# A change to a kernel

A Trainium2 kernel in Tile. Each change is traced through the code before it is run; then its result is given, and at the end why.

## The inputs

From the reference program:

~~~python
kernel_name = 'mk_perceiver_d2_seqx_r4_4dc64f'
~~~

The reference program's inputs, by name, type and shape:

~~~text
x: float32 [16, 64, 256]
ctx_1024: float32 [16, 1601, 256]
L0_xattn_Wq: float32 [256, 256]
L0_xattn_bq: float32 [256]
L0_xattn_Wk: float32 [256, 256]
L0_xattn_bk: float32 [256]
L0_xattn_Wv: float32 [256, 256]
L0_xattn_bv: float32 [256]
L0_attn_in_proj_w: float32 [1024, 256]
L0_attn_in_proj_b: float32 [1024]
L0_attn_conv_w: float32 [512, 1, 4]
L0_attn_conv_b: float32 [512]
L0_attn_x_proj_w: float32 [48, 512]
L0_attn_dt_proj_w: float32 [512, 16]
L0_attn_dt_proj_b: float32 [512]
L0_attn_A_log: float32 [512, 16]
L0_attn_D_param: float32 [512]
L0_attn_out_proj_w: float32 [256, 512]
L0_attn_out_proj_b: float32 [256]
L0_ffn_W_fc: float32 [1024, 256]
L0_ffn_W_proj: float32 [256, 1024]
L1_xattn_Wq: float32 [256, 256]
L1_xattn_bq: float32 [256]
L1_xattn_Wk: float32 [256, 256]
L1_xattn_bk: float32 [256]
L1_xattn_Wv: float32 [256, 256]
L1_xattn_bv: float32 [256]
L1_xattn_Wo: float32 [256, 256]
L1_xattn_bo: float32 [256]
L1_attn_Wq: float32 [256, 256]
L1_attn_bq: float32 [256]
L1_attn_Wk: float32 [256, 256]
L1_attn_bk: float32 [256]
L1_attn_Wv: float32 [256, 256]
L1_attn_bv: float32 [256]
L1_attn_Wo: float32 [256, 256]
L1_attn_bo: float32 [256]
L1_attn_Wtq: float32 [2, 256]
L1_attn_btq: float32 [2]
L1_attn_Wfq: float32 [256, 2]
L1_attn_bfq: float32 [256]
L1_ffn_gate_w: float32 [256, 8]
L1_ffn_gate_b: float32 [8]
L1_ffn_w1: float32 [8, 256, 256]
L1_ffn_b1: float32 [8, 256]
L1_ffn_w2: float32 [8, 256, 256]
L1_ffn_b2: float32 [8, 256]
~~~

## The kernel

This version passes the check below. Parts that the changes do not touch are left out, as marked.

~~~python
import math
from contextlib import ExitStack
import numpy as np
import concourse.bass as bass
import concourse.tile as tile
from concourse import mybir
from concourse.masks import make_identity
from concourse._compat import with_exitstack
F32 = mybir.dt.float32
BF16 = mybir.dt.bfloat16
I32 = mybir.dt.int32
AF = mybir.ActivationFunctionType
ALU = mybir.AluOpType
AX = mybir.AxisListType
PSUM = bass.MemoryType.PSUM
P = 128
B, L, D = 16, 64, 256
NT = B * L
KC = D // P
NQ = B // 4
LK = 1601
NKB = LK // P
KTAIL = LK - NKB * P
KCHUNKS = ((0, 4), (4, 7), (7, 10), (10, 13))
DIN = 512
NE = DIN // P
DST = 16
DTR = 16
DCONV = 4
DFF = 1024
NF = DFF // P
H, DH = 16, 16
NX = 8
EPS = 1e-5
NEG = -3.0e38
RSQRT_SEED = float(0x5F3759DF)
CX_BUFS, CT_BUFS = 10, 7
ON_CHIP = ((0, 1), (), (), ())
SPIKES_AT = (
    float.fromhex("0x1.f41c24p-3"),
    float.fromhex("0x1.db1abcp-2"),
    float.fromhex("0x1.5f53c4p-1"),
    float.fromhex("0x1.cfda18p-1"),
    float.fromhex("0x1.157f9cp+0"),
)
LOG1P_ROOTS = (
    (2.32173898, 0.65758749),
    (1.42477506, 1.64383487),
    (0.08227071, 1.80487547),
    (-1.00935637, 1.05171244),
)
LOG1P_K = 0.0052319779695178285 ** 0.125
class Group:
    def __init__(self, xs, q0, nq):
        self.q0, self.tiles = q0, xs[q0 : q0 + nq]
        self.nt = 2 * nq
        self.nb = 2 * self.nt
        self.t = self.nb * L
        self.b0 = 4 * q0
    def x(self, i):
        return self.tiles[i // 2][:, i % 2, :]
    def x2(self, i):
        return self.tiles[i // 2]
@with_exitstack
def kernel_body(ctx: ExitStack, tc: tile.TileContext, a: dict, out: bass.AP):
    nc = tc.nc
    cpool = ctx.enter_context(tc.tile_pool(name="const", bufs=1))
    ln_pool = {}
    stp = ctx.enter_context(tc.tile_pool(name="stat", bufs=4))
    drp = ctx.enter_context(
        tc.tile_pool(name="dram", bufs=2, space=bass.MemoryType.DRAM)
    )
    psm = ctx.enter_context(tc.tile_pool(name="psm", bufs=2, space=PSUM))
    class Lane:
        def __init__(self, name, banks, pool, bufs):
            self.name, self.banks, self.pool, self.bufs = name, banks, pool, bufs
            self.turn = 0
        def mm(self, shape=(P, 512)):
            self.turn = (self.turn + 1) % len(self.banks)
            tag = self.banks[self.turn]
            return psm.tile(
                list(shape), F32, tag=tag, name="mm", bufs=1 if tag in "eg" else 2
            )
        def t2(self, shape=(P, 512), dt=F32):
            return self.pool.tile(
                list(shape), dt, tag="t2" + self.name, name="t2", bufs=self.bufs
            )
        def small(self, shape, tag, dt=F32):
            return stp.tile(list(shape), dt, tag=self.name + tag, name=tag, bufs=2)
    lane = [None]
    def mm(shape=(P, 512)):
        return lane[0].mm(shape)
    def t2(shape=(P, 512)):
        return lane[0].t2(shape)
    def small(shape, tag, dt=F32):
        return lane[0].small(shape, tag, dt)
    def behind(ins, first):
        tc.add_manual_dep(
            ins.ins, first.ins.name,
            mybir.DependencyInfo(
                mybir.DependencyClass.NoSync, mybir.DependencyReason.DATA
            ),
            reason="issue order",
        )
    last_load = [None]
    def dma(out, in_):
        ins = nc.sync.dma_start(out=out, in_=in_)
        if last_load[0] is not None:
            behind(ins, last_load[0])
        last_load[0] = ins
    ident = cpool.tile([P, P], F32, name="ident")
    make_identity(nc, ident)
    identb = cpool.tile([P, P], BF16, name="identb")
    nc.vector.tensor_copy(identb, ident)
    eye64 = cpool.tile([P, L], F32, name="eye64")
    nc.vector.tensor_add(eye64, ident[:, 0:L], ident[:, L:P])
    halves = cpool.tile([P, P], F32, name="halves")
    nc.gpsimd.memset(halves, 0.0)
    nc.gpsimd.memset(halves[0:L, 0:L], 1.0)
    nc.gpsimd.memset(halves[L:P, L:P], 1.0)
    causal = cpool.tile([P, L], F32, name="causal")
# ... lines 122 to 132 left out
    cneg = cpool.tile([P, 8, L], BF16, name="cneg")
    nc.vector.tensor_scalar(
        cneg, causal.unsqueeze(1).to_broadcast([P, 8, L]), -1.0, -NEG, ALU.add, ALU.mult
    )
    hsel = cpool.tile([P, 4], F32, name="hsel")
    nc.vector.tensor_reduce(
        hsel,
        ident.rearrange("p (q s d) -> p s q d", s=4, d=DH),
        AX.XY,
        ALU.add,
    )
    edesc = cpool.tile([P, NX], F32, name="edesc")
    for e in range(NX):
        nc.gpsimd.memset(edesc[:, e : e + 1], float(NX - e))
    lpb = cpool.tile([P, len(LOG1P_ROOTS)], F32, name="lpb")
    for k, (re, _) in enumerate(LOG1P_ROOTS):
        nc.gpsimd.memset(lpb[:, k : k + 1], -LOG1P_K * re)
    xs = [cpool.tile([P, 2, D], F32, name=f"x{q}") for q in range(NQ)]
    def load_x(q):
        dma(out=xs[q], in_=a["x"].rearrange("(q i p) d -> q p i d", q=NQ, p=P)[q])
    def load(pool, name, shape, src):
        t = pool.tile(shape, F32, name=name)
        dma(out=t, in_=src)
        return t
    def load_w(pool, name):
        rows, cols = a[name].shape
        return load(
            pool, name, [P, rows // P, cols], a[name].rearrange("(c p) n -> p c n", p=P)
        )
    def load_row(pool, name):
        n = a[name].shape[0]
        return load(pool, name, [P, n], a[name].partition_broadcast(P))
    turn = [0]
    def evac(dst, src):
        turn[0] = (turn[0] + 1) % 3
        if turn[0] < 2:
            nc.scalar.copy(dst, src)
        else:
            nc.vector.tensor_copy(dst, src)
    def rsqrt(v, shape, tag):
        t = small(shape, tag + "i", I32)
        y = small(shape, tag + "y")
        w = small(shape, tag + "w")
        nc.vector.tensor_scalar(t, v.bitcast(I32), 1, None, ALU.logical_shift_right)
        nc.vector.tensor_scalar(y.bitcast(I32), t, -1.0, RSQRT_SEED, ALU.mult, ALU.add)
        for _ in range(3):
            nc.vector.scalar_tensor_tensor(w, y, -0.5, y, ALU.mult, ALU.mult)
            nc.vector.tensor_mul(w, w, v)
            nc.vector.scalar_tensor_tensor(y, w, 1.5, y, ALU.add, ALU.mult)
        return y
    def ht_tile(g, name):
        k = lane[0].name
        return ln_pool[k].tile(
            [P, KC, g.t], F32, tag=f"hT{k}", name=name, bufs=2
        )
    def layernorm(g):
        h = ln_pool[lane[0].name].tile(
# ... lines 190 to 197 left out
        ve = small([P, g.nt], "ve")
        nc.vector.tensor_scalar(ve, mv[:, :, 1], EPS, None, ALU.add)
        rstd = rsqrt(ve, [P, g.nt], "ln")
        for i in range(g.nt):
            nc.vector.tensor_scalar(
                h[:, i, :], g.x(i), mv[:, i, 0:1], rstd[:, i : i + 1],
                ALU.subtract, ALU.mult,
            )
        for c0 in range(0, KC, 4 // g.nt):
            nk = 4 // g.nt
            pt = mm()
            for c in range(nk):
                for j in range(g.nt):
                    k = c * g.nt + j
                    nc.tensor.transpose(
                        pt[:, k * P : (k + 1) * P],
                        h[:, j, (c0 + c) * P : (c0 + c + 1) * P],
                        ident,
                    )
            evac(hT[:, c0 : c0 + nk, :].rearrange("p c t -> p (c t)"), pt)
        return h, hT
    def add_row(g, row):
        for t in g.tiles:
            nc.gpsimd.tensor_add(t, t, rows(row, 2))
    def proj_T(w, src, oc, ps=None, first=None):
        nk = w.shape[1]
        if ps is None:
            ps = mm([P, src.shape[-1]])
        for kc in range(nk):
            ins = nc.tensor.matmul(
                ps, w[:, kc, oc * P : (oc + 1) * P], src[:, kc, :],
                start=(kc == 0), stop=(kc == nk - 1),
            )
            if first is not None:
                behind(ins, first)
        return ps
    def proj_tok(srcT, w, i):
        nk = w.shape[1]
        ps = mm([P, 2, D])
        for j in range(2):
            for kc in range(nk):
# ... lines 239 to 244 left out
                )
        return ps
    def rows(t, n):
        return t.unsqueeze(1).to_broadcast([P, n, t.shape[-1]])
    blocks = [(j, P if j < NKB else KTAIL) for j in range(NKB + 1)]
    def l0_cross_weights(wp):
        w = {}
        w["wqT"] = load_w(wp, "L0_xattn_WqT")
        w["wkT"] = load_w(wp, "L0_xattn_WkT")
        w["bq"] = load(wp, "L0_xattn_bq", [P, KC], a["L0_xattn_bq"])
        w["bk"] = load(wp, "L0_xattn_bk", [P, KC], a["L0_xattn_bk"])
        w["wv"] = load_w(wp, "L0_xattn_Wv")
        w["bv"] = load_row(wp, "L0_xattn_bv")
        return w
    def l0_cross_prep(wp, w):
        w["qk"] = wp.tile([P, KC, D], F32, name="wqk")
        for c in range(KC):
            ps = mm([P, D])
            for o in range(KC):
# ... lines 264 to 266 left out
                )
            evac(w["qk"][:, c, :], ps)
        ps = mm([P, 5])
        for c in range(KC):
# ... lines 271 to 282 left out
            nc.tensor.matmul(
                ps[:, 4:5], w["bq"][:, o : o + 1].to_broadcast([P, P]),
                w["bk"][:, o : o + 1], start=(o == 0), stop=(o == KC - 1),
            )
        w["qkb"] = wp.tile([P, 5], F32, name="qkb")
        nc.vector.tensor_copy(w["qkb"], ps)
    def l0_cross(g, w, cp, wide, on_chip):
        h, hT = layernorm(g)
        add_row(g, w["bv"])
        qkT = ht_tile(g, "qkT")
        ps = mm([P, KC, g.t])
        for c in range(KC):
            proj_T(w["qk"], hT, c, ps[:, c, :])
            nc.scalar.activation(
                qkT[:, c, :], ps[:, c, :], AF.Identity, bias=w["qkb"][:, c : c + 1]
            )
        ps = mm([P, g.nt])
        for i in range(g.nt):
            for kc in range(KC):
                nc.tensor.matmul(
                    ps[:, i : i + 1], hT[:, kc, i * P : (i + 1) * P],
                    w["qkb"][:, 2 + kc : 3 + kc],
                    start=(kc == 0), stop=(kc == KC - 1),
                )
        qb = small([P, g.nt], "qb")
        nc.vector.tensor_scalar(qb, ps, w["qkb"][:, 4:5], None, ALU.add)
        scale = 1.0 / math.sqrt(D)
        state = {}
        def scores(i, q):
            pair = [2 * i, 2 * i + 1]
            j0, j1 = KCHUNKS[q]
            wd = sum(n for _, n in blocks[j0:j1])
            nat, ctr = [], []
            for b in pair:
                if i not in on_chip:
                    t = cp.tile([P, KC, 512], F32, tag="cT", name="cT", bufs=CT_BUFS)
                    dma(
                        out=t[:, :, :wd],
                        in_=a["ctxT"][g.b0 + b].rearrange("(c p) k -> p c k", p=P)[
                            :, :, j0 * P : j0 * P + wd
                        ],
                    )
                    ctr.append(t)
            for b in pair:
                c = cp.tile([P, 4, D], F32, tag="cx", name="cx", bufs=CX_BUFS)
                jf = min(j1, NKB)
                dma(
                    out=c[:, 0 : jf - j0, :],
                    in_=a["ctx"][g.b0 + b, 0 : NKB * P, :].rearrange(
                        "(p j) d -> p j d", j=NKB
                    )[:, j0:jf, :],
                )
                if j1 > NKB:
                    dma(
                        out=c[:KTAIL, NKB - j0, :], in_=a["ctx"][g.b0 + b, NKB * P :, :]
                    )
                nat.append(c)
            if i in on_chip:
                for r in range(2):
                    t = cp.tile([P, KC, 512], F32, tag="cT", name="cT", bufs=CT_BUFS)
                    for kc in range(KC):
                        pt = psm.tile([P, 512], F32, tag="ht", name="ct")
                        for j, n in blocks[j0:j1]:
                            o = (j - j0) * P
                            nc.tensor.transpose(
                                pt[:, o : o + n],
                                nat[r][:n, j - j0, kc * P : (kc + 1) * P],
                                ident[:n, :n],
                            )
                        evac(t[:, kc, :wd], pt[:, :wd])
                    ctr.append(t)
            s_ps = mm()
            for kc in range(KC):
                for r, b in enumerate(pair):
                    nc.tensor.matmul(
                        s_ps[r * L : (r + 1) * L, :wd],
                        qkT[:, kc, b * L : (b + 1) * L],
                        ctr[r][:, kc, :wd],
                        start=(kc == 0), stop=(kc == KC - 1),
                    )
            mx = small([P, 1], "xmx")
            nc.vector.tensor_reduce(mx, s_ps[:, :wd], AX.X, ALU.max)
            if q > 0:
                nc.vector.tensor_max(mx, mx, state[i, "mx"])
            nb = small([P, 1], "xnb")
            nc.vector.scalar_tensor_tensor(
                nb, mx, qb[:, i : i + 1], qb[:, i : i + 1], ALU.add, ALU.subtract
            )
            nc.vector.tensor_scalar(nb, nb, -scale, None, ALU.mult)
            ssum = small([P, 1], "xsum")
            pr = wide.tile([P, 512], F32, tag="pr", name="pr", bufs=3)
            nc.scalar.activation(
                pr[:, :wd], s_ps[:, :wd], AF.Exp, bias=nb, scale=scale, accum_out=ssum
            )
            shrink = None
            if q > 0:
                shrink = small([P, 1], "xshr")
                nc.vector.tensor_sub(shrink, nb, state[i, "nb"])
                nc.scalar.activation(shrink, shrink, AF.Exp)
                nc.vector.scalar_tensor_tensor(
                    ssum, state[i, "sum"], shrink, ssum, ALU.mult, ALU.add
                )
            state[i, "mx"], state[i, "nb"], state[i, "sum"] = mx, nb, ssum
            return nat, pr, shrink
        def values(i, q, nat, pr, shrink):
            j0, j1 = KCHUNKS[q]
            pt = mm([P, 4, P])
            for j, n in blocks[j0:j1]:
                o = (j - j0) * P
                nc.tensor.transpose(pt[:n, j - j0, :], pr[:, o : o + n], ident)
            prT = wide.tile([P, 4, P], F32, tag="prT", name="prT", bufs=2)
            jf = min(j1, NKB)
            evac(prT[:, 0 : jf - j0, :], pt[:, 0 : jf - j0, :])
            if j1 > NKB:
                nc.scalar.copy(prT[:KTAIL, NKB - j0, :], pt[:KTAIL, NKB - j0, :])
            o_ps = mm([P, D])
            for j, n in blocks[j0:j1]:
                for r in range(2):
                    nc.tensor.matmul(
                        o_ps[r * L : (r + 1) * L, :],
                        prT[:n, j - j0, r * L : (r + 1) * L],
                        nat[r][:n, j - j0, :],
                        start=(j == j0), stop=(j == j1 - 1),
                    )
            if q == 0:
                state[i, "acc"] = wide.tile([P, D], F32, tag="acc", name="acc", bufs=2)
                nc.scalar.copy(state[i, "acc"], o_ps)
            else:
                acc = state[i, "acc"]
                nc.vector.scalar_tensor_tensor(acc, acc, shrink, o_ps, ALU.mult, ALU.add)
            if q == len(KCHUNKS) - 1:
                rs = small([P, 1], "xrs")
                nc.vector.reciprocal(rs, state[i, "sum"])
                nc.vector.tensor_scalar(acc, acc, rs, None, ALU.mult)
                t_ps = mm([P, KC, P])
                for kc in range(KC):
                    nc.tensor.transpose(
                        t_ps[:, kc, :], acc[:, kc * P : (kc + 1) * P], ident
                    )
                oT = t2([P, KC, P])
                evac(oT, t_ps)
                f_ps = mm([P, D])
                for kc in range(KC):
                    nc.tensor.matmul(
                        f_ps, oT[:, kc, :], w["wv"][:, kc, :],
                        start=(kc == 0), stop=(kc == KC - 1),
                    )
                nc.vector.tensor_add(g.x(i), g.x(i), f_ps)
        steps = [(i, q) for i in range(g.nt) for q in range(len(KCHUNKS))]
        ready = scores(*steps[0])
        for k, step in enumerate(steps):
            coming = scores(*steps[k + 1]) if k + 1 < len(steps) else None
            values(*step, *ready)
            ready = coming
    def l0_ssm_weights(wp):
        n = "L0_attn_"
        w = {}
        w["in_w"] = load_w(wp, n + "in_proj_wT")
        w["in_b"] = load(wp, "in_b", [P, 2 * NE], a[n + "in_proj_b"])
        w["conv_w"] = load(wp, "conv_w", [P, NE, DCONV], a[n + "conv_w"])
        w["conv_b"] = load(wp, "conv_b", [P, NE], a[n + "conv_b"])
        w["xp_w"] = load_w(wp, n + "x_proj_wT")
        w["dt_w"] = load(wp, "dt_w", [DTR, DIN], a[n + "dt_proj_wT"])
        w["dt_b"] = load(wp, "dt_b", [P, NE], a[n + "dt_proj_b"])
        w["A_log"] = load(wp, "A_log", [P, NE, DST], a[n + "A_log"])
        w["D"] = load(wp, "D", [P, NE], a[n + "D_param"])
        w["out_w"] = load_w(wp, n + "out_proj_wT")
        w["out_b"] = load_row(wp, n + "out_proj_b")
        return w
    def l0_ssm_prep(wp, w):
        w["am"] = wp.tile([P, NE, DST], F32, name="am")
        nc.scalar.activation(w["am"], w["A_log"], AF.Exp)
        nc.vector.tensor_scalar(w["am"], w["am"], -1.0, None, ALU.mult)
        for k in ("conv_w", "conv_b"):
            nc.vector.tensor_scalar(w[k], w[k], 0.5, None, ALU.mult)
        w["res_b"] = wp.tile([P, NE], F32, name="res_b")
        nc.vector.tensor_scalar(w["res_b"], w["in_b"][:, NE:], 0.5, None, ALU.mult)
        w["xpad"] = []
        for k in range(2):
            xp = wp.tile([P, 4, L + DCONV - 1], F32, name=f"xpad{k}")
            nc.gpsimd.memset(xp[:, :, 0 : DCONV - 1], 0.0)
            w["xpad"].append(xp)
    def l0_ssm_front(g, w, sp):
        h, hT = layernorm(g)
        add_row(g, w["out_b"])
        st = {"hT": hT}
        u = sp.tile([P, NE, g.t], F32, tag="u", name="u", bufs=2)
        delta = sp.tile([P, NE, g.t], F32, tag="delta", name="delta", bufs=2)
        yk = sp.tile([P, g.nt, DIN], F32, tag="yk", name="yk", bufs=2)
        st |= {"u": u, "delta": delta, "yk": yk}
        for c0 in range(0, NE, 2):
            ps = mm([P, 2, g.t])
            cv = t2([P, 2, g.nb, L])
            for k in range(2):
                c = c0 + k
                proj_T(w["in_w"], hT, c, ps[:, k, :])
                xp = w["xpad"][k]
                nc.scalar.activation(
                    xp[:, :, DCONV - 1 :], ps[:, k, :].rearrange("p (b l) -> p b l", l=L),
                    AF.Identity, bias=w["in_b"][:, c : c + 1],
                )
                nc.vector.tensor_scalar(
                    cv[:, k], xp[:, :, 0:L], w["conv_w"][:, c, 0:1],
                    w["conv_b"][:, c : c + 1], ALU.mult, ALU.add,
                )
                for j in range(1, DCONV):
                    nc.vector.scalar_tensor_tensor(
                        cv[:, k], xp[:, :, j : j + L], w["conv_w"][:, c, j : j + 1],
                        cv[:, k], ALU.mult, ALU.add,
                    )
            cvf = cv.rearrange("p c b l -> p c (b l)")
            th = t2([P, 2, g.t])
            nc.scalar.activation(th, cvf, AF.Tanh)
            nc.vector.scalar_tensor_tensor(
                u[:, c0 : c0 + 2, :], th, 1.0, cvf, ALU.add, ALU.mult
            )
        ps = mm([P, g.t])
        for kc in range(NE):
# ... lines 501 to 504 left out
        dbl = sp.tile([96, g.t], F32, tag="dbl", name="dbl", bufs=2)
        nc.scalar.copy(dbl, ps[0:96, :])
        b_rows = drp.tile([DST, g.t], F32, tag="b_rows", name="b_rows")
        nc.sync.dma_start(out=b_rows, in_=dbl[32 : 32 + DST, :])
        ct_ps = mm([P, g.nt, DST])
        for i in range(g.nt):
            nc.tensor.transpose(
                ct_ps[:, i, :], dbl[64 : 64 + DST, i * P : (i + 1) * P],
                ident[64 : 64 + DST, 64 : 64 + DST],
            )
        ct = sp.tile([P, g.nt, DST], F32, tag="ct", name="ct", bufs=2)
        nc.vector.tensor_copy(ct, ct_ps)
        st |= {"b_rows": b_rows, "ct": ct}
        for c0 in range(0, NE, 2):
            ps = mm([P, 2, g.t])
            rl, e = t2([P, 2, g.t]), t2([P, 2, g.t])
            for k in range(2):
                c = c0 + k
# ... lines 523 to 525 left out
                )
                bias = w["dt_b"][:, c : c + 1]
                nc.scalar.activation(rl[:, k, :], ps[:, k, :], AF.Relu, bias=bias)
                nc.scalar.activation(e[:, k, :], ps[:, k, :], AF.Abs, bias=bias)
            nc.scalar.activation(e, e, AF.Exp, scale=-1.0)
            acc = delta[:, c0 : c0 + 2, :]
            for k, (_, im) in enumerate(LOG1P_ROOTS):
                s = t2([P, 2, g.t])
                nc.scalar.activation(
                    s, e, AF.Square, scale=LOG1P_K, bias=lpb[:, k : k + 1]
                )
                nc.vector.scalar_tensor_tensor(
                    acc, s, (LOG1P_K * im) ** 2, acc if k else e, ALU.add, ALU.mult
                )
            nc.gpsimd.tensor_add(acc, acc, rl)
            ud = t2([P, 2, g.t])
            pt = mm([P, g.nt, 2, P])
            for k in range(2):
                c = c0 + k
                nc.scalar.activation(
                    ud[:, k, :], u[:, c, :], AF.Identity, scale=w["D"][:, c : c + 1]
                )
                for i in range(g.nt):
                    nc.tensor.transpose(
                        pt[:, i, k, :], ud[:, k, i * P : (i + 1) * P], ident
                    )
            nc.scalar.copy(
                yk[:, :, c0 * P : (c0 + 2) * P], pt.rearrange("p i k d -> p i (k d)")
            )
            nc.gpsimd.tensor_mul(u[:, c0 : c0 + 2, :], u[:, c0 : c0 + 2, :], acc)
        return st
    def l0_ssm_scan(g, w, sp, st):
        u, delta, yk, ct = st["u"], st["delta"], st["yk"], st["ct"]
        da_t = [psm.tile([P, 2, g.nb, L], F32, tag="da", name="da") for _ in range(2)]
        for t in da_t:
            nc.vector.memset(t[:, :, :, 0:1], 0.0)
        for n in range(DST):
            if n % 2 == 0:
                bn = sp.tile([P, 2, g.t], F32, tag="bn", name="bn", bufs=3)
# ... lines 565 to 568 left out
            for c0 in range(0, NE, 2):
                da = da_t[c0 // 2]
                for k in range(2):
                    nc.scalar.activation(
                        da[:, k, :, 1:],
                        delta[:, c0 + k, :].rearrange("p (b l) -> p b l", l=L)[:, :, 1:],
                        AF.Exp, scale=w["am"][:, c0 + k, n : n + 1],
                    )
                db = sp.tile([P, 2, g.t], F32, tag="db", name="db", bufs=3)
# ... lines 578 to 581 left out
                hc = sp.tile([P, 2, g.t], F32, tag="hs", name="hs", bufs=5)
                nc.vector.tensor_tensor_scan(
                    hc.rearrange("p c t -> p (c t)"), da.rearrange("p c b l -> p (c b l)"),
                    db.rearrange("p c t -> p (c t)"), 0.0, ALU.mult, ALU.add,
                )
                hs.append(hc)
            for i in range(g.nt):
                pt = psm.tile([P, NE, P], F32, tag="ht", name="ht")
                for c in range(NE):
                    tr = nc.tensor.transpose(
                        pt[:, c, :], hs[c // 2][:, c % 2, i * P : (i + 1) * P], ident
                    )
                nc.vector.scalar_tensor_tensor(
# ... lines 595 to 622 left out
    def l0_ffn(g, w, gp):
        h, hT = layernorm(g)
        f = gp.tile([P, NF, g.t], F32, tag="big" + lane[0].name, name="f")
# ... lines 626 to 642 left out
    def l1_cross_prep(w, wp):
        ps = mm([P, D])
        for c in range(KC):
            nc.tensor.matmul(
                ps, w["bv"][:, c : c + 1].to_broadcast([P, P]), w["wo"][:, c, :],
                start=(c == 0), stop=(c == KC - 1),
            )
        nc.vector.tensor_add(w["bo"], w["bo"], ps)
# ... lines 651 to 666 left out
    def l1_cross_keys(g, w, gp):
        cT = ht_tile(g, "c64T")
# ... lines 669 to 673 left out
        big = gp.tile(
# ... lines 675 to 690 left out
        wv = w["wv"].rearrange("p c (j h d) -> p c h j d", h=2, d=DH)
        for b0 in range(0, g.nb, 4):
# ... lines 693 to 705 left out
    def l1_cross(g, w, gp, kv):
# ... lines 707 to 712 left out
        for i in range(g.nt):
# ... lines 714 to 733 left out
            for s_ps in s_all:
# ... lines 735 to 744 left out
                pT = gp.tile([P, 4, P], F32, tag="pT" + lane[0].name, name="pT", bufs=2)
# ... lines 746 to 777 left out
    def l1_self_prep(w, wp):
        w["wrep"] = wp.tile([P, KC, 2, L], F32, name="wrep")
        nc.vector.tensor_copy(
            w["wrep"], w["wtq"].unsqueeze(3).to_broadcast([P, KC, 2, L])
        )
        w["f3"] = w["fq"]
        nc.vector.scalar_tensor_tensor(
            w["f3"], w["fq"], 0.1, w["bo3"], ALU.mult, ALU.add
        )
    def l1_self(g, w, gp):
        h, hT = layernorm(g)
        big = gp.tile([P, 9 * g.t], F32, tag="big" + lane[0].name, name="sa")
        used = [0]
        spots = {}
        def gt(shape, name, spot=None):
            n = math.prod(shape[1:])
            if spot is None:
                spots[name] = used[0]
                used[0] += n
            o = spots[spot or name]
            letters = "abcd"[: len(shape) - 1]
            return big[:, o : o + n].rearrange(
                f"p ({' '.join(letters)}) -> p {' '.join(letters)}",
                **dict(zip(letters, shape[1:])),
            )
# ... lines 803 to 837 left out
        def batch_sum(src, tag):
            s = small([P, g.nt], tag)
            nc.vector.tensor_reduce(s, src, AX.X, ALU.add)
            ps = mm([P, g.nt])
            nc.tensor.matmul(ps, halves, s, start=True, stop=True)
            return ps
# ... lines 844 to 883 left out
        pt = mm([P, g.nt, P])
# ... lines 885 to 897 left out
        for i in range(0, g.nt, 2):
            nc.vector.tensor_add(
                v[:, i : i + 2, :], proj_tok(hT, w["wv"], i), rows(w["bv"], 2)
            )
        s_ps = mm(bshp)
        for i in range(g.nt):
            for c in range(KC):
                for r in range(2):
                    tok = slice((2 * i + r) * L, (2 * i + r + 1) * L)
                    nc.tensor.matmul(
                        s_ps[r * L : (r + 1) * L, i, :], qT[:, c, tok], kT[:, c, tok],
                        start=(c == 0), stop=(c == KC - 1),
                    )
        sm = gt(bshp, "sm2")
        nc.vector.scalar_tensor_tensor(
            sm, s_ps, 1.0 / math.sqrt(D), dist, ALU.mult, ALU.add
        )
        mx = small([P, g.nt], "smx")
        nc.vector.tensor_reduce(mx, sm, AX.X, ALU.max)
        nc.vector.tensor_sub(sm, sm, mx.unsqueeze(2).to_broadcast(bshp))
        nc.scalar.activation(sm, sm, AF.Exp)
        su = small([P, g.nt], "ssu")
        nc.vector.tensor_reduce(su, sm, AX.X, ALU.add)
        rs = small([P, g.nt], "srs")
        nc.vector.reciprocal(rs, su)
        pb = gt([P, g.nt, P], "pb", "sq")
        nc.gpsimd.memset(pb, 0.0)
        for r in range(2):
            hf = slice(r * L, (r + 1) * L)
            nc.vector.tensor_mul(
                pb[hf, :, hf], sm[hf], rs[hf].unsqueeze(2).to_broadcast([L, g.nt, L])
            )
        pt = mm([P, g.nt, P])
        for j in range(g.nt):
            nc.tensor.transpose(pt[:, j, :], pb[:, j, :], ident)
        pbT = gt([P, g.nt, P], "pbT", "diff")
        nc.scalar.copy(pbT, pt)
        cxT = gt([P, KC, g.t], "cxT", "qT2")
        nk = 512 // g.t
        for c0 in range(0, KC, nk):
            ps = mm([P, nk, g.t])
            for c in range(nk):
                for i in range(g.nt):
# ... lines 941 to 944 left out
                    )
            evac(cxT[:, c0 : c0 + nk, :], ps)
        for i in range(0, g.nt, 2):
            nc.gpsimd.tensor_add(g.x2(i), g.x2(i), h[:, i : i + 2, :])
# ... lines 949 to 957 left out
    def l1_moe(g, w, mp):
# ... lines 959 to 970 left out
        def first_best(src, tag):
            m = small([P, g.nt], "m" + tag)
            nc.vector.tensor_reduce(m, src, AX.X, ALU.max)
            oh = small(shp, "oh" + tag)
            nc.vector.tensor_tensor(
                oh, src, m.unsqueeze(2).to_broadcast(shp), ALU.is_equal
            )
            nc.vector.tensor_mul(oh, oh, ed)
            nc.vector.tensor_reduce(m, oh, AX.X, ALU.max)
            nc.vector.tensor_tensor(
                oh, ed, m.unsqueeze(2).to_broadcast(shp), ALU.is_equal
            )
            return oh
        oh1 = first_best(s, "1")
        s2 = small(shp, "s2")
        nc.vector.scalar_tensor_tensor(s2, oh1, NEG, s, ALU.mult, ALU.add)
        oh2 = first_best(s2, "2")
        comb = small(shp, "comb")
        nc.vector.tensor_add(comb, oh1, oh2)
        nc.vector.tensor_mul(comb, comb, s)
        cbT = mp.tile([NX, g.nt, P], F32, tag="cbT", name="cbT", bufs=1)
        pt = mm([P, g.nt, P])
        for j in range(g.nt):
            nc.tensor.transpose(pt[:NX, j, :], comb[:, j, :], ident)
        nc.scalar.copy(cbT, pt[:NX])
        for i in range(0, g.nt, 2):
            ps = mm([P, 2, D])
# ... lines 998 to 1002 left out
        for e in range(NX):
            he = mp.tile([P, KC, g.t], F32, tag="he", name="he", bufs=2)
            for oc in range(KC):
                nc.scalar.activation(
                    he[:, oc, :], proj_T(w["w1"][:, e], hT, oc), AF.Relu,
                    bias=w["b1"][:, e * KC + oc : e * KC + oc + 1],
                )
            for i in range(0, g.nt, 2):
                ps = proj_tok(he, w["w2"][:, e], i)
                for j in range(2):
                    nc.vector.scalar_tensor_tensor(
                        g.x(i + j), ps[:, j, :], comb[:, i + j, e : e + 1],
                        g.x(i + j), ALU.mult, ALU.add,
                    )
        for k, t in enumerate(g.tiles):
            dma(
                out=out.rearrange("(q i p) d -> q p i d", q=NQ, p=P)[g.q0 + k], in_=t
            )
    def late_weights():
        late = ctx.enter_context(tc.tile_pool(name="late", bufs=1, side="right"))
        wf = {"fc": load_w(late, "L0_ffn_W_fcT"), "proj": load_w(late, "L0_ffn_W_projT")}
        n = "L1_xattn_"
        wc = {k: load_w(late, f"{n}W{k[1:]}T") for k in ("wq", "wqs", "wk", "wks", "wv", "wo")}
        wc |= {k: load(late, n + k, [P, KC], a[n + k]) for k in ("bq", "bqs", "bk", "bks", "bv")}
        wc["bo"] = load_row(late, n + "bo")
        wc |= {k: load(late, k, [P, L], a["rope_" + k]) for k in ("cosq", "sinq", "cosk", "sink")}
        l1_cross_prep(wc, late)
        n = "L1_attn_"
        wa = {k: load_w(late, f"{n}W{k[1]}T") for k in ("wq", "wk", "wv", "wo")}
        wa |= {k: load(late, n + k, [P, KC], a[n + k]) for k in ("bq", "bk")}
        wa["bv"] = load_row(late, n + "bv")
        wa["wtq"] = load_w(late, n + "WtqT")
        wa["btq"] = load_row(late, n + "btq")
        wa["fq"] = late.tile([3, D], F32, name="fq")
        dma(out=wa["fq"][0:2, :], in_=a[n + "WfqT"])
        dma(out=wa["fq"][2:3, :], in_=a[n + "bfq"])
        wa["bo3"] = late.tile([3, D], F32, name="bo3")
        nc.gpsimd.memset(wa["bo3"], 0.0)
        dma(out=wa["bo3"][2:3, :], in_=a[n + "bo"])
        l1_self_prep(wa, late)
        return wf, wc, wa
    gq = [Group(xs, q, 1) for q in range(NQ)]
    w0 = ctx.enter_context(tc.tile_pool(name="w0", bufs=1))
    right = ExitStack()
    wxp = right.enter_context(tc.tile_pool(name="wx", bufs=1, side="right"))
    cp = right.enter_context(tc.tile_pool(name="cx", bufs=1, side="right"))
    wide = right.enter_context(tc.tile_pool(name="wide", bufs=2, side="right"))
    left = ExitStack()
    sp = left.enter_context(tc.tile_pool(name="ssm", bufs=1))
    front = Lane("f", ("f", "f", "e"), wide, 2)
    before = Lane("p", ("g",), sp, 6)
    after = Lane("a", ("ht",), sp, 3)
    ln_pool |= {"f": wide, "p": sp}
    lane[0] = front
    load_x(0)
    wx = l0_cross_weights(wxp)
    l0_cross_prep(wxp, wx)
    for q in range(1, NQ):
        load_x(q)
    for q in range(NQ):
        lane[0] = front
        l0_cross(gq[q], wx, cp, wide, ON_CHIP[q])
        if q == 0:
            ws = l0_ssm_weights(w0)
            l0_ssm_prep(w0, ws)
        if q == NQ - 1:
            right.close()
            wf, wc, wa = late_weights()
        lane[0] = before
        st = l0_ssm_front(gq[q], ws, sp)
        l0_ssm_scan(gq[q], ws, sp, st)
        lane[0] = after
        l0_ssm_back(gq[q], ws, st)
    gp = ctx.enter_context(tc.tile_pool(name="grp", bufs=1, side="right"))
    ln_pool["0"] = ln_pool["1"] = gp
    lanes = [Lane("0", ("f",), gp, 3), Lane("1", ("e", "g"), gp, 3)]
    def layers(q):
        lane[0] = lanes[q % 2]
        l0_ffn(gq[q], wf, gp)
        kv = l1_cross_keys(gq[q], wc, gp)
        l1_cross(gq[q], wc, gp, kv)
        l1_self(gq[q], wa, gp)
# ... lines 1085 to 1087 left out
    moe = ctx.enter_context(tc.tile_pool(name="moe", bufs=1))
# ... lines 1089 to 1096 left out
    for k in ("w1", "w2"):
        wm[k] = load(
            moe, k, [P, NX, KC, D], a[n + k].rearrange("e (c p) n -> p e c n", p=P)
        )
    last = Lane("m", ("ht", "da"), moe, 4)
    for q in (0, 1):
        lane[0] = last
# ... lines 1104 to 1109 left out
def _columns(v):
    v = v.reshape((v.shape[0] // P, P) + v.shape[1:])
    return v.swapaxes(0, 1)
def _arrange(i):
    ctx = i["ctx_1024"]
    n = {"x": i["x"].reshape(NT, D), "ctx": ctx}
    perm = np.concatenate(
        [np.arange(NKB * P).reshape(P, NKB).T.reshape(-1), np.arange(NKB * P, LK)]
    )
    n["ctxT"] = ctx[:, perm, :].transpose(0, 2, 1)
    n["c64T"] = ctx[:, :L, :].reshape(NT, D).T
    n["L0_xattn_Wv"] = i["L0_xattn_Wv"]
    n["L0_xattn_WqT"] = i["L0_xattn_Wq"].T
# ... lines 1123 to 1151 left out
    )
    ang = np.arange(L).astype(np.float32)[None, :] * inv[np.arange(P) % half][:, None]
    sign = np.where(np.arange(P) % DH < half, -1.0, 1.0).astype(np.float32)[:, None]
    cos = np.cos(ang).astype(np.float32)
    sin = np.sin(ang).astype(np.float32) * sign
    for k, s in (("q", DH ** -0.5), ("k", 1.0)):
        n["rope_cos" + k] = cos * np.float32(s)
        n["rope_sin" + k] = sin * np.float32(s)
    return {k: np.ascontiguousarray(v) for k, v in n.items()}
def kernel(**inputs):
    import concourse.bacc as bacc
# ... lines 1163 to 1166 left out
    for name, v in given.items():
        arrays[f"in_{name}"] = v
        aps[name] = nc.dram_tensor(
            f"in_{name}", v.shape, mybir.dt.from_np(v.dtype), kind="ExternalInput"
        ).ap()
    out = nc.dram_tensor("out_0", (NT, D), F32, kind="ExternalOutput").ap()
    with tile.TileContext(nc, schedule_with_timeline_sim=True) as tc:
        kernel_body(tc, aps, out)
    r = run_bass_kernel_spmd(nc, [arrays], core_ids=[0])
    return r.results[0]["out_0"].reshape(B, L, D)
~~~

## The check

Each version is built for the chip and then run in the instruction-level simulator with its race detector on. The run must end, and the outputs must be finite and agree with the reference within bounds. A version can fail by a data race, a semaphore race, a deadlock, NaN or inf, wrong values, a read of memory that it has not written, or a refusal by the build. The simulator fills memory that was never written with NaN and refuses most reads of bytes that still belong to an earlier tile. Tile gives a tile its slot at its first write; tiles of one tag take their slots in the order in which the code first writes them, while other ready work may be reordered; a deadlock over slots is found when the kernel is built. The race detector takes semaphore waits and drains, with what follows from them, as order. Queue order serves between TensorE's matmuls and transposes, except in the row-tile case below; on another engine it does not order a compute instruction's write after an earlier compute instruction's read, whatever the distance. It also counts as data races, when nothing orders them, two engines on one PSUM bank and 32-partition quadrant, reads included; two matmuls from different row tiles of one tiling mode into one bank and quadrant; and two Pool instructions in which different Q7 cores both read or both write the same 16 partitions, the cores being counted from each operand's start partition. A wait on an engine's compute instruction covers its earlier compute instructions. Most reads of SBUF or PSUM bytes last written under another tensor's name are refused, padding included.

## Change 1, to the kernel above

~~~diff
--- before.py
+++ after.py
@@ -35,7 +35,7 @@
 NEG = -3.0e38
 RSQRT_SEED = float(0x5F3759DF)
 CX_BUFS, CT_BUFS = 10, 7
-ON_CHIP = ((0, 1), (), (), ())
+ON_CHIP = ((0,), (), (), ())
 SPIKES_AT = (
     float.fromhex("0x1.f41c24p-3"),
     float.fromhex("0x1.db1abcp-2"),
@@ -307,38 +307,51 @@
         qb = small([P, g.nt], "qb")
         nc.vector.tensor_scalar(qb, ps, w["qkb"][:, 4:5], None, ALU.add)
         scale = 1.0 / math.sqrt(D)
-        state = {}
-        def scores(i, q):
-            pair = [2 * i, 2 * i + 1]
-            j0, j1 = KCHUNKS[q]
-            wd = sum(n for _, n in blocks[j0:j1])
-            nat, ctr = [], []
-            for b in pair:
-                if i not in on_chip:
-                    t = cp.tile([P, KC, 512], F32, tag="cT", name="cT", bufs=CT_BUFS)
+        nch = len(KCHUNKS)
+        def width(q):
+            return sum(n for _, n in blocks[slice(*KCHUNKS[q])])
+        def load_keys(i):
+            pair = (2 * i, 2 * i + 1)
+            ctr, nat = {}, {}
+            if i not in on_chip:
+                for q in range(nch):
+                    j0, wd = KCHUNKS[q][0], width(q)
+                    for r, b in enumerate(pair):
+                        t = cp.tile([P, KC, 512], F32, tag="cT", name="cT", bufs=CT_BUFS)
+                        dma(
+                            out=t[:, :, :wd],
+                            in_=a["ctxT"][g.b0 + b].rearrange("(c p) k -> p c k", p=P)[
+                                :, :, j0 * P : j0 * P + wd
+                            ],
+                        )
+                        ctr[q, r] = t
+            for q in range(nch):
+                j0, j1 = KCHUNKS[q]
+                jf = min(j1, NKB)
+                for r, b in enumerate(pair):
+                    c = cp.tile([P, 4, D], F32, tag="cx", name="cx", bufs=CX_BUFS)
                     dma(
-                        out=t[:, :, :wd],
-                        in_=a["ctxT"][g.b0 + b].rearrange("(c p) k -> p c k", p=P)[
-                            :, :, j0 * P : j0 * P + wd
-                        ],
-                    )
-                    ctr.append(t)
-            for b in pair:
-                c = cp.tile([P, 4, D], F32, tag="cx", name="cx", bufs=CX_BUFS)
-                jf = min(j1, NKB)
-                dma(
-                    out=c[:, 0 : jf - j0, :],
-                    in_=a["ctx"][g.b0 + b, 0 : NKB * P, :].rearrange(
-                        "(p j) d -> p j d", j=NKB
-                    )[:, j0:jf, :],
-                )
-                if j1 > NKB:
-                    dma(
-                        out=c[:KTAIL, NKB - j0, :], in_=a["ctx"][g.b0 + b, NKB * P :, :]
-                    )
-                nat.append(c)
-            if i in on_chip:
+                        out=c[:, 0 : jf - j0, :],
+                        in_=a["ctx"][g.b0 + b, 0 : NKB * P, :].rearrange(
+                            "(p j) d -> p j d", j=NKB
+                        )[:, j0:jf, :],
+                    )
+                    if j1 > NKB:
+                        dma(
+                            out=c[:KTAIL, NKB - j0, :],
+                            in_=a["ctx"][g.b0 + b, NKB * P :, :],
+                        )
+                    nat[q, r] = c
+            return ctr, nat
+        def scores(i, ctr, nat):
+            pr = wide.tile([P, LK], F32, tag="pr", name="pr", bufs=2)
+            mq = small([P, nch], "xmq")
+            for q in range(nch):
+                j0, j1 = KCHUNKS[q]
+                wd = width(q)
                 for r in range(2):
+                    if i not in on_chip:
+                        continue
                     t = cp.tile([P, KC, 512], F32, tag="cT", name="cT", bufs=CT_BUFS)
                     for kc in range(KC):
                         pt = psm.tile([P, 512], F32, tag="ht", name="ct")
@@ -346,94 +359,79 @@
                             o = (j - j0) * P
                             nc.tensor.transpose(
                                 pt[:, o : o + n],
-                                nat[r][:n, j - j0, kc * P : (kc + 1) * P],
+                                nat[q, r][:n, j - j0, kc * P : (kc + 1) * P],
                                 ident[:n, :n],
                             )
                         evac(t[:, kc, :wd], pt[:, :wd])
-                    ctr.append(t)
-            s_ps = mm()
-            for kc in range(KC):
-                for r, b in enumerate(pair):
-                    nc.tensor.matmul(
-                        s_ps[r * L : (r + 1) * L, :wd],
-                        qkT[:, kc, b * L : (b + 1) * L],
-                        ctr[r][:, kc, :wd],
-                        start=(kc == 0), stop=(kc == KC - 1),
-                    )
-            mx = small([P, 1], "xmx")
-            nc.vector.tensor_reduce(mx, s_ps[:, :wd], AX.X, ALU.max)
-            if q > 0:
-                nc.vector.tensor_max(mx, mx, state[i, "mx"])
+                    ctr[q, r] = t
+                s_ps = mm()
+                for kc in range(KC):
+                    for r in range(2):
+                        b = 2 * i + r
+                        nc.tensor.matmul(
+                            s_ps[r * L : (r + 1) * L, :wd],
+                            qkT[:, kc, b * L : (b + 1) * L],
+                            ctr[q, r][:, kc, :wd],
+                            start=(kc == 0), stop=(kc == KC - 1),
+                        )
+                nc.vector.tensor_scalar(
+                    pr[:, j0 * P : j0 * P + wd], s_ps[:, :wd], qb[:, i : i + 1], None,
+                    ALU.add, ALU.max, accum_out=mq[:, q : q + 1],
+                )
             nb = small([P, 1], "xnb")
-            nc.vector.scalar_tensor_tensor(
-                nb, mx, qb[:, i : i + 1], qb[:, i : i + 1], ALU.add, ALU.subtract
-            )
+            nc.vector.tensor_reduce(nb, mq, AX.X, ALU.max)
             nc.vector.tensor_scalar(nb, nb, -scale, None, ALU.mult)
             ssum = small([P, 1], "xsum")
-            pr = wide.tile([P, 512], F32, tag="pr", name="pr", bufs=3)
-            nc.scalar.activation(
-                pr[:, :wd], s_ps[:, :wd], AF.Exp, bias=nb, scale=scale, accum_out=ssum
-            )
-            shrink = None
-            if q > 0:
-                shrink = small([P, 1], "xshr")
-                nc.vector.tensor_sub(shrink, nb, state[i, "nb"])
-                nc.scalar.activation(shrink, shrink, AF.Exp)
-                nc.vector.scalar_tensor_tensor(
-                    ssum, state[i, "sum"], shrink, ssum, ALU.mult, ALU.add
-                )
-            state[i, "mx"], state[i, "nb"], state[i, "sum"] = mx, nb, ssum
-            return nat, pr, shrink
-        def values(i, q, nat, pr, shrink):
-            j0, j1 = KCHUNKS[q]
-            pt = mm([P, 4, P])
-            for j, n in blocks[j0:j1]:
-                o = (j - j0) * P
-                nc.tensor.transpose(pt[:n, j - j0, :], pr[:, o : o + n], ident)
-            prT = wide.tile([P, 4, P], F32, tag="prT", name="prT", bufs=2)
-            jf = min(j1, NKB)
-            evac(prT[:, 0 : jf - j0, :], pt[:, 0 : jf - j0, :])
-            if j1 > NKB:
-                nc.scalar.copy(prT[:KTAIL, NKB - j0, :], pt[:KTAIL, NKB - j0, :])
-            o_ps = mm([P, D])
-            for j, n in blocks[j0:j1]:
-                for r in range(2):
-                    nc.tensor.matmul(
-                        o_ps[r * L : (r + 1) * L, :],
-                        prT[:n, j - j0, r * L : (r + 1) * L],
-                        nat[r][:n, j - j0, :],
-                        start=(j == j0), stop=(j == j1 - 1),
-                    )
-            if q == 0:
-                state[i, "acc"] = wide.tile([P, D], F32, tag="acc", name="acc", bufs=2)
-                nc.scalar.copy(state[i, "acc"], o_ps)
-            else:
-                acc = state[i, "acc"]
-                nc.vector.scalar_tensor_tensor(acc, acc, shrink, o_ps, ALU.mult, ALU.add)
-            if q == len(KCHUNKS) - 1:
-                rs = small([P, 1], "xrs")
-                nc.vector.reciprocal(rs, state[i, "sum"])
-                nc.vector.tensor_scalar(acc, acc, rs, None, ALU.mult)
-                t_ps = mm([P, KC, P])
-                for kc in range(KC):
+            nc.scalar.activation(pr, pr, AF.Exp, bias=nb, scale=scale, accum_out=ssum)
+            rs = small([P, 1], "xrs")
+            nc.vector.reciprocal(rs, ssum)
+            return pr, rs
+        def values(i, nat, pr, rs):
+            o_ps = psm.tile([P, D], F32, tag="e", name="o", bufs=1)
+            for q in range(nch):
+                j0, j1 = KCHUNKS[q]
+                pt = mm([P, 4, P])
+                for j, n in blocks[j0:j1]:
                     nc.tensor.transpose(
-                        t_ps[:, kc, :], acc[:, kc * P : (kc + 1) * P], ident
-                    )
-                oT = t2([P, KC, P])
-                evac(oT, t_ps)
-                f_ps = mm([P, D])
-                for kc in range(KC):
-                    nc.tensor.matmul(
-                        f_ps, oT[:, kc, :], w["wv"][:, kc, :],
-                        start=(kc == 0), stop=(kc == KC - 1),
-                    )
-                nc.vector.tensor_add(g.x(i), g.x(i), f_ps)
-        steps = [(i, q) for i in range(g.nt) for q in range(len(KCHUNKS))]
-        ready = scores(*steps[0])
-        for k, step in enumerate(steps):
-            coming = scores(*steps[k + 1]) if k + 1 < len(steps) else None
-            values(*step, *ready)
-            ready = coming
+                        pt[:n, j - j0, :], pr[:, j * P : j * P + n], ident
+                    )
+                prT = wide.tile([P, 4, P], F32, tag="prT", name="prT", bufs=2)
+                jf = min(j1, NKB)
+                nc.scalar.copy(prT[:, 0 : jf - j0, :], pt[:, 0 : jf - j0, :])
+                if j1 > NKB:
+                    nc.scalar.copy(prT[:KTAIL, NKB - j0, :], pt[:KTAIL, NKB - j0, :])
+                for j, n in blocks[j0:j1]:
+                    for r in range(2):
+                        nc.tensor.matmul(
+                            o_ps[r * L : (r + 1) * L, :],
+                            prT[:n, j - j0, r * L : (r + 1) * L],
+                            nat[q, r][:n, j - j0, :],
+                            start=(j == 0), stop=(j == NKB),
+                        )
+            o = t2([P, D])
+            nc.scalar.activation(o, o_ps, AF.Identity, scale=rs)
+            t_ps = mm([P, KC, P])
+            for kc in range(KC):
+                nc.tensor.transpose(t_ps[:, kc, :], o[:, kc * P : (kc + 1) * P], ident)
+            oT = t2([P, KC, P])
+            nc.scalar.copy(oT, t_ps)
+            f_ps = mm([P, D])
+            for kc in range(KC):
+                nc.tensor.matmul(
+                    f_ps, oT[:, kc, :], w["wv"][:, kc, :],
+                    start=(kc == 0), stop=(kc == KC - 1),
+                )
+            nc.vector.tensor_add(g.x(i), g.x(i), f_ps)
+        keys = load_keys(0)
+        ready = scores(0, *keys)
+        for i in range(g.nt):
+            nat = keys[1]
+            if i + 1 < g.nt:
+                keys = load_keys(i + 1)
+                coming = scores(i + 1, *keys)
+            values(i, nat, *ready)
+            if i + 1 < g.nt:
+                ready = coming
     def l0_ssm_weights(wp):
         n = "L0_attn_"
         w = {}
@@ -1049,8 +1047,8 @@
     wide = right.enter_context(tc.tile_pool(name="wide", bufs=2, side="right"))
     left = ExitStack()
     sp = left.enter_context(tc.tile_pool(name="ssm", bufs=1))
-    front = Lane("f", ("f", "f", "e"), wide, 2)
-    before = Lane("p", ("g",), sp, 6)
+    front = Lane("f", ("f",), wide, 2)
+    before = Lane("p", ("g",), sp, 5)
     after = Lane("a", ("ht",), sp, 3)
     ln_pool |= {"f": wide, "p": sp}
     lane[0] = front
~~~

### Trace

1. The hunks, in diff order.
- `ON_CHIP` becomes `((0,), (), (), ())`: only pair 0 of group 0 transposes its keys on chip.
- `scores` by (i, q) splits into `load_keys(i)`, which makes up to 8 `cT` tiles (7 slots) and 8 `cx` tiles (10 slots), and `scores(i, ctr, nat)`. `pr` is now [P, 1601] with bufs=2, and a new small `mq` [P, 4] appears.
- The score epilogue becomes a `tensor_scalar` with `accum_out`. One max, one Exp over the whole row and one reciprocal follow. `xmx` and `xshr` go.
- `values(i, ...)` accumulates all 13 blocks into `o_ps`, tag "e", bufs=1. `acc` goes, and `o` uses t2.
- The driver loop runs over i only.
- `front` has only tag "f"; `before` has 5 t2 slots instead of 6.

2. Widths and indices. LK = 1601, NKB = 12, KTAIL = 1601 - 1536 = 65. `width` gives 512, 384, 384 and 128 + 128 + 65 = 321, in total 1601. The writes `pr[:, j0 * P : j0 * P + wd]` cover 0:512, 512:896, 896:1280 and 1280:1601, with no gap. `nc.scalar.activation(pr, pr, AF.Exp, ...)` therefore reads only written bytes. `values` reads `pr[:, j * P : j * P + n]`, ending at 1536 + 65 = 1601. In bounds.

3. Who writes `ctr` and `nat`? Off chip, `load_keys` fills `ctr[q, r]` for all eight keys, and the on-chip branch is skipped by `continue`. On chip, `load_keys` leaves `ctr` empty and `scores` sets `ctr[q, r] = t` before `s_ps` uses it. Columns :wd are written by `evac(t[:, kc, :wd], ...)` or by the DMA, and :wd is what is read. `nat[q, r][:n, j - j0, :]` for q=3, j=12 is row slot 2 with 65 partitions, written by the tail DMA `c[:KTAIL, NKB - j0, :]`. The main DMA writes slots 0:2. Every read has its writer.

4. Does pair 0 take its own `nat` after `keys` is replaced? Trip i=0: `nat = keys[1]` is taken first, then `keys = load_keys(1)` and `coming = scores(1, ...)`, then `values(0, nat, *ready)`, then `ready = coming`. Trip i=1: `nat` is pair 1's, nothing is loaded, and `values(1)` runs. With g.nt = 2 that is all. The pairing is right.

5. Can the `cx` slots deadlock? Pair 0 holds 8 of 10. Pair 1's first two take slots 9 and 10; the third needs a release from `values(0)`. `values(0)` has its `pt` in tag "f" after all four `s_ps` of `scores(1)`, so those must be written first. They need `ctr` of pair 1. Pair 1 is off chip in every group now, and `load_keys` issues its `cT` DMAs ahead of the `cx` DMAs, so the chain made by `behind(ins, last_load[0])` does not put them behind the blocked load. Had pair 1 of group 0 remained on chip, `scores(1)` would need all eight `nat` tiles; `(0,)` removes that cycle. `scores(1)` completes, `values(0)` releases the q=0 tiles, and the chain moves.

6. And `cT`, with 8 tiles in 7 slots? In group 1, pair 0, loads 1 to 7 go at once. Load 8 (q=3, r=1) needs the q=0, r=0 tile released. Its readers are the q=0 matmuls, which need only loads 1 and 2 and `qkT`; `qkT` comes from x and the weights, loaded earlier in the chain. For pair 1 the slots come from `scores(0)`, and again its eighth from its own q=0 matmuls. On chip in group 0, each tile's transposes are followed in code by the matmul that releases it, and `nat` has all eight tiles inside ten slots. No cycle there either.

7. Across groups: `load_keys(0)` of group 1 wants `cx` slots held by pair 1 of group 0. Their last reader is `values(1)` of group 0, earlier in code and needing no later load. The loads for `ws` come between in the chain, into a bufs=1 pool. At the last group `right.close()` follows `values(1)`. Progress holds.

8. PSUM. f 2 + e 1 + g 1 + da 2 + ht 2 = 8 banks, as before. In front work, `ps`, `s_ps`, `pt`, `t_ps` and `f_ps` in "f" are each evacuated without needing a later "f" tile. `o_ps` [P, 256] fp32 is 1 KiB, one bank. It stays open through four `pt` tiles, which lie in other banks. Pair 1's `o_ps` waits for pair 0's read by `nc.scalar.activation(o, o_ps, ...)`, which depends on nothing later.

9. Accumulation flags. `start=(j == 0), stop=(j == NKB)`: j runs 0..12 over all q, so each half gets one start and one stop. Halves r=0 and r=1 write partitions 0:64 and 64:128. The Trainium skill's PSUM page states that a first matmul clears bits in its bank only over the quadrants written, so r=1's start spares r=0's sum. K is 128 or 65, so all these matmuls begin at row 0 and span more than 64 rows; no different row tiles meet in the bank. The sum is kept.

10. The new `tensor_scalar`. Input is PSUM fp32, scalar `qb[:, i : i + 1]` is SBUF [P, 1] fp32, output is SBUF fp32, and there is one PSUM tensor input. The PSUM page knows `tensor_scalar` with an accumulator output. With scalar2 None, ALU.max serves as the reduction into `mq[:, q : q + 1]`. The Trainium skill does not say how the builder maps that form, so this stays a small risk. A max from a different starting value would only shift the exponent, and the shift cancels through `ssum`. All four `mq` columns are written before `tensor_reduce(nb, mq, ...)`, and Tile supplies the waits.

11. Arithmetic. pr = s + qb, nb = -scale * max(s + qb), and exp(scale * pr + nb) is at most about 1. `ssum` covers all 1601 columns. `rs` scales `o_ps` per partition by `AF.Identity, scale=rs`, which is a linear normalisation before `wv`. `shrink` is needless since one maximum serves all chunks. Key order is unchanged between `ctxT` and `nat`. This equals the former online softmax up to rounding, with a 1601-term sum near 1 or above.

12. Small tags in flight. `xmq`, `xnb`, `xsum`, `xrs` have 2 slots, and `scores(1)` takes the second while `rs` of pair 0 is live. `pr`: pair 0 in slot 0, pair 1 in slot 1; group 1's `scores(0)` comes after `values(0)` in code. `o` and `oT` share "t2f" with 2 slots: pair 1's `o` needs pair 0's `o` released by its transposes. Enough.

13. Five t2 slots in `before`. The densest printed stretch is `rl, e`, then s1..s4, then `ud`. With rl, e, s1, s2, s3 held, s4 takes s1's slot once the first `scalar_tensor_tensor` has read it; `ud` takes another s slot. Five suffice in the printed lines; parts of `l0_ssm_scan` and `l0_ssm_front` are left out.

14. Space. `pr` goes from 3 * 2048 = 6144 to 2 * 6404 = 12808 bytes, `acc` drops 2 * 1024 = 2048, and `before` drops one slot of 2 * 256 * 4 = 2048. Net growth is 12808 - 6144 - 2048 - 2048 = 2568 bytes plus padding, less `xmx` and `xshr`. `layernorm`'s h buffers are left out of the print, so the total cannot be formed. The slot taken from `before` pays for part of the growth. A refusal for space stays possible and unproved.

15. Weighing. No fault follows from the printed lines. The riskiest new access is pair 1's `cx` loads waiting on `values(0)`, whose `pt` stands behind `scores(1)` in tag "f"; `if i not in on_chip:` with the `cT` loads issued first closes it. What remains is the unseen space total and the accumulator form. The forecast is that the version should pass.

Verdict before the run: it passes the check (chance of passing: 80 in 100).

### Result

The version passed the check.

## Why change 1 passed

A near version deadlocked:

~~~text
DeadlockException: Deadlock detected!
Tile da_1725 (needed by I-1727, InstMemset from kernel.py::559) is waiting for a slot of tag 'da' (without tag= or offset=, a tile's tag is its name) of pool 'psm' (bufs=2); all of that tag's slots are held by da_809, da_810.
Tile cx_354 (needed by I-355, InstDMACopy from kernel.py::107) is waiting for a slot of tag 'cx' (without tag= or offset=, a tile's tag is its name) of pool 'cx' (bufs=10); all of that tag's slots are held by cx_207, cx_209, cx_211, cx_213, cx_215, cx_217, cx_219, cx_222, cx_350, cx_352.
[cut]
~~~

From that version to this one:

~~~diff
--- before.py
+++ after.py
@@ -36,5 +36,5 @@
 RSQRT_SEED = float(0x5F3759DF)
 CX_BUFS, CT_BUFS = 10, 7
-ON_CHIP = ((0, 1), (), (), ())
+ON_CHIP = ((0,), (), (), ())
 SPIKES_AT = (
     float.fromhex("0x1.f41c24p-3"),
~~~

The easiest place to break is the `cx` tag. `load_keys(1)` makes eight `cx` tiles while pair 0 still holds eight of the ten slots, so only two fit. The third needs a release from `values(0)`. Its first `pt = mm([P, 4, P])` stands in tag "f" (bufs 2) behind the four `s_ps = mm()` tiles of `scores(1)`. The rule, from the check text, is that tiles of one tag are first written in code order, so `scores(1)` must get its keys without the missing `cx` tiles.

`ON_CHIP = ((0,), (), (), ())` ensures this. For pair 1, `if i not in on_chip:` loads `cT` from `ctxT`, and those DMAs are issued before the `cx` ones, so `behind(ins, last_load[0])` does not hold them back.

In the near version, pair 1 of group 0 was on chip. Its transposes read `nat[q, r]` for every q, so `scores(1)` needed the unloaded tiles while `values(0)` stood behind it. The message fits: `cx_354` waits on ten slots, likely eight of pair 0 (`cx_207` to `cx_222`) and two of pair 1 (`cx_350`, `cx_352`). The `da_1725` wait is likely a later group's scan, held up by the same stall.

The trace in hindsight. The forecast was right. Step 5 decided it and named the near version's cycle before the message was seen. Step 10 is false in "would only shift the exponent, and the shift cancels": it cancels only while the exponentials do not underflow. A start far above every score would leave `ssum` at 0 and `rs` infinite. The pass settles the accumulator form and its max for these inputs, and the build settles the space doubt of step 14. Its growth recounts to 2568 bytes, but its total of about 207 KB leaves out the stat pool. Steps 13 and 14 rested partly on left-out lines.

To carry over. When loads are grouped per pair and the next pair's scores are placed ahead of this pair's values, count the slots left for the next pair. Then check that its scores read none of the tiles that must wait for a slot which only this pair's values can release.
